# Loop peeling and ring-exact semaphore waits in the edge ranking and record writing stages

A Trainium2 kernel in raw Bass, reviewed for correctness before it was run.

## The reference

~~~python
import numpy as np
import jax
import jax.numpy as jnp
def _softmax(x, axis=-1):
    return jax.nn.softmax(x, axis=axis)
def _gelu(x):
    return jax.nn.gelu(x, approximate=True)
def _silu(x):
    return jax.nn.silu(x)
def _sigmoid(x):
    return jax.nn.sigmoid(x)
def _layernorm(x, axis=-1, eps=1e-05):
    m = jnp.mean(x, axis=axis, keepdims=True)
    v = jnp.var(x, axis=axis, keepdims=True)
    return (x - m) / jnp.sqrt(v + eps)
def _scatter_add(tgt, idx, src, axis=0):
    return tgt.at[idx].add(src)
def _segment_sum(src, seg, n):
    return jax.ops.segment_sum(src, seg, n)
kernel_name = 'mk_gnn_resnorm_d4_gnn_r8_bb08ed'
def setup_inputs(seed: int=0):
    np.random.seed(seed)
    _w = jnp.asarray
    def _rec_inputs():
        import jax
        import jax.numpy as jnp
        _gk = jax.random.key(seed)
        x = -8.776e-05 + 1 * jax.random.normal(jax.random.fold_in(_gk, 1), (1250, 512), jnp.float32)
        src = jax.random.randint(jax.random.fold_in(_gk, 2), (20000,), 0, 1250, jnp.int32)
        dst = jax.random.randint(jax.random.fold_in(_gk, 3), (20000,), 0, 1250, jnp.int32)
        _o = jnp.argsort(dst, stable=True)
        src = src[_o]
        dst = dst[_o]
        edge_type_2 = jax.random.randint(jax.random.fold_in(_gk, 15), (20000,), 0, 2, jnp.int32)
        edge_type_8 = jax.random.randint(jax.random.fold_in(_gk, 16), (20000,), 0, 8, jnp.int32)
        edge_weight = jax.random.uniform(jax.random.fold_in(_gk, 17), (20000,), jnp.float32, 0.0, 0.999999)
        return (x, src, dst, edge_type_2, edge_type_8, edge_weight)
    x, src, dst, edge_type_2, edge_type_8, edge_weight = _rec_inputs()
    def _L0_gnn_setup():
        import jax, jax.numpy as jnp
        import numpy as np
        N_NODES = 1250
        N_EDGES = 20000
        D_FEAT = 512
        OUT_CH = 512
        key = jax.random.key(seed)
        k1, k2, k3, k4 = jax.random.split(key, 4)
        x = jax.random.normal(k1, (N_NODES, D_FEAT), dtype=jnp.float32)
        edge_index = jax.random.randint(k2, (N_EDGES, 2), 0, N_NODES, dtype=jnp.int64)
        W = jax.random.normal(k3, (OUT_CH, 2 * D_FEAT), dtype=jnp.float32) / np.sqrt(2 * D_FEAT)
        b = jax.random.normal(k4, (OUT_CH,), dtype=jnp.float32) * 0.01
        return {'x': x, 'edge_index': edge_index, 'num_local_nodes': N_NODES, 'W': W, 'b': b}
    _L0_gnn_all = _L0_gnn_setup()
    _L0_gnn_in = {k: v for k, v in _L0_gnn_all.items() if k in ('W', 'b')}
    del _L0_gnn_all
    def _L1_gnn_setup():
        import jax, jax.numpy as jnp
        import numpy as np
        N, IN_DIM, H, D, E = (6250, 512, 8, 64, 100000)
        NEG_SLOPE = 0.2
        LN_EPS = 1e-05
        key = jax.random.key(seed)
        ks = jax.random.split(key, 8)
        x = jax.random.normal(ks[0], (N, IN_DIM), dtype=jnp.float32)
        edge_index = jax.random.randint(ks[1], (2, E), 0, N, dtype=jnp.int64)
        edge_type = jax.random.randint(ks[2], (E,), 0, 8, dtype=jnp.int64)
        edge_weight = jax.random.uniform(ks[3], (E,), dtype=jnp.float32)
        W = jax.random.normal(ks[4], (H * D, IN_DIM), dtype=jnp.float32) * (1.0 / np.sqrt(IN_DIM))
        a_src = jax.random.normal(ks[5], (H, D), dtype=jnp.float32) * (1.0 / np.sqrt(D))
        a_dst = jax.random.normal(ks[6], (H, D), dtype=jnp.float32) * (1.0 / np.sqrt(D))
        et_emb = jax.random.normal(ks[7], (8, H), dtype=jnp.float32)
        ln_gamma = jnp.ones((H * D,), dtype=jnp.float32)
        ln_beta = jnp.zeros((H * D,), dtype=jnp.float32)
        return {'x': x, 'edge_index': edge_index, 'edge_type': edge_type, 'edge_weight': edge_weight, 'W': W, 'a_src': a_src, 'a_dst': a_dst, 'et_emb': et_emb, 'ln_gamma': ln_gamma, 'ln_beta': ln_beta}
    _L1_gnn_all = _L1_gnn_setup()
    _L1_gnn_in = {k: v for k, v in _L1_gnn_all.items() if k in ('W', 'a_src', 'a_dst', 'et_emb', 'ln_gamma', 'ln_beta')}
    del _L1_gnn_all
    def _L2_gnn_setup():
        import jax, jax.numpy as jnp
        import numpy as np
        N_NODES = 1250
        N_EDGES = 20000
        IN_DIM = 512
        OUT_DIM = 512
        LN_EPS = 1e-05
        key = jax.random.key(seed)
        k_x, k_src, k_ws, k_wn = jax.random.split(key, 4)
        x = jax.random.normal(k_x, (N_NODES, IN_DIM), dtype=jnp.float32)
        edge_src = jax.random.randint(k_src, (N_EDGES,), 0, N_NODES, dtype=jnp.int32)
        edge_dst = jnp.repeat(jnp.arange(N_NODES, dtype=jnp.int32), N_EDGES // N_NODES)
        deg = jnp.full((N_NODES,), float(N_EDGES // N_NODES), dtype=jnp.float32)
        scale = 1.0 / np.sqrt(IN_DIM)
        W_self = jax.random.normal(k_ws, (OUT_DIM, IN_DIM), dtype=jnp.float32) * scale
        W_neigh = jax.random.normal(k_wn, (OUT_DIM, IN_DIM), dtype=jnp.float32) * scale
        bias = jnp.zeros((OUT_DIM,), dtype=jnp.float32)
        gamma = jnp.ones((OUT_DIM,), dtype=jnp.float32)
        beta = jnp.zeros((OUT_DIM,), dtype=jnp.float32)
        return {'x': x, 'edge_src': edge_src, 'edge_dst': edge_dst, 'deg': deg, 'W_self': W_self, 'W_neigh': W_neigh, 'bias': bias, 'gamma': gamma, 'beta': beta}
    _L2_gnn_all = _L2_gnn_setup()
    _L2_gnn_in = {k: v for k, v in _L2_gnn_all.items() if k in ('W_self', 'W_neigh', 'bias', 'gamma', 'beta')}
    del _L2_gnn_all
    def _L3_gnn_setup():
        import jax, jax.numpy as jnp
        import numpy as np
        NUM_RELATIONS = 2
        NUM_BASES = 30
        HIDDEN = 512
        N_NODES = 1250
        N_EDGES = 20000
        def rgcn_gate_layer(x, row, col, edge_type, basis, att, gate_w, root, bias):
            H = x.shape[1]
            w = jnp.einsum('rb,bio->rio', att, basis)
            x_j = x[col]
            msgs = []
            for r in range(NUM_RELATIONS):
                gate = jax.nn.sigmoid(x_j @ gate_w[r, :, 0])
                msgs.append(gate[:, None] * x_j @ w[r])
            msg = jnp.where((edge_type == 0)[:, None], msgs[0], msgs[1])
            agg = jax.ops.segment_sum(msg, row, num_segments=x.shape[0])
            return agg + x @ root + bias
        key = jax.random.key(seed)
        ks = jax.random.split(key, 16)
        H, R, B = (HIDDEN, NUM_RELATIONS, NUM_BASES)
        bound = 1.0 / np.sqrt(B * H)
        u = lambda k, shape: jax.random.uniform(k, shape, jnp.float32, -bound, bound)
        inp = {'x': jax.random.normal(ks[0], (N_NODES, H), jnp.float32), 'edge_index': jax.random.randint(ks[1], (2, N_EDGES), 0, N_NODES, jnp.int32), 'edge_type': jax.random.randint(ks[2], (N_EDGES,), 0, R, jnp.int32), 'basis1': u(ks[3], (B, H, H)), 'att1': u(ks[4], (R, B)), 'gate_w1': u(ks[5], (R, H, 1)), 'root1': u(ks[6], (H, H)), 'bias1': u(ks[7], (H,)), 'basis2': u(ks[8], (B, H, H)), 'att2': u(ks[9], (R, B)), 'gate_w2': u(ks[10], (R, H, 1)), 'root2': u(ks[11], (H, H)), 'bias2': u(ks[12], (H,))}
        return inp
    _L3_gnn_all = _L3_gnn_setup()
    _L3_gnn_in = {k: v for k, v in _L3_gnn_all.items() if k in ('basis1', 'att1', 'gate_w1', 'root1', 'bias1', 'basis2', 'att2', 'gate_w2', 'root2', 'bias2')}
    del _L3_gnn_all
    return {'x': x, 'src': src, 'dst': dst, 'edge_type_2': edge_type_2, 'edge_type_8': edge_type_8, 'edge_weight': edge_weight, 'L0_gnn_W': _L0_gnn_in['W'], 'L0_gnn_b': _L0_gnn_in['b'], 'L1_gnn_W': _L1_gnn_in['W'], 'L1_gnn_a_src': _L1_gnn_in['a_src'], 'L1_gnn_a_dst': _L1_gnn_in['a_dst'], 'L1_gnn_et_emb': _L1_gnn_in['et_emb'], 'L1_gnn_ln_gamma': _L1_gnn_in['ln_gamma'], 'L1_gnn_ln_beta': _L1_gnn_in['ln_beta'], 'L2_gnn_W_self': _L2_gnn_in['W_self'], 'L2_gnn_W_neigh': _L2_gnn_in['W_neigh'], 'L2_gnn_bias': _L2_gnn_in['bias'], 'L2_gnn_gamma': _L2_gnn_in['gamma'], 'L2_gnn_beta': _L2_gnn_in['beta'], 'L3_gnn_basis1': _L3_gnn_in['basis1'], 'L3_gnn_att1': _L3_gnn_in['att1'], 'L3_gnn_gate_w1': _L3_gnn_in['gate_w1'], 'L3_gnn_root1': _L3_gnn_in['root1'], 'L3_gnn_bias1': _L3_gnn_in['bias1'], 'L3_gnn_basis2': _L3_gnn_in['basis2'], 'L3_gnn_att2': _L3_gnn_in['att2'], 'L3_gnn_gate_w2': _L3_gnn_in['gate_w2'], 'L3_gnn_root2': _L3_gnn_in['root2'], 'L3_gnn_bias2': _L3_gnn_in['bias2']}
def reference(x, src, dst, edge_type_2, edge_type_8, edge_weight, L0_gnn_W, L0_gnn_b, L1_gnn_W, L1_gnn_a_src, L1_gnn_a_dst, L1_gnn_et_emb, L1_gnn_ln_gamma, L1_gnn_ln_beta, L2_gnn_W_self, L2_gnn_W_neigh, L2_gnn_bias, L2_gnn_gamma, L2_gnn_beta, L3_gnn_basis1, L3_gnn_att1, L3_gnn_gate_w1, L3_gnn_root1, L3_gnn_bias1, L3_gnn_basis2, L3_gnn_att2, L3_gnn_gate_w2, L3_gnn_root2, L3_gnn_bias2):
    import jax
    import jax.numpy as jnp
    def _L0_gnn_ref(x, edge_index, num_local_nodes, W, b):
        import jax, jax.numpy as jnp
        import numpy as np
        N_NODES = 1250
        N_EDGES = 20000
        D_FEAT = 512
        OUT_CH = 512
        src = edge_index[:, 0]
        tgt = edge_index[:, 1]
        x_i = x[src]
        x_j = x[tgt]
        x_ij = jnp.concatenate([x_i, x_j], axis=1)
        m_ij = jax.nn.relu(x_ij @ W.T + b)
        out = jax.ops.segment_sum(m_ij, src, num_segments=num_local_nodes)
        return out
    def _L1_gnn_ref(x, edge_index, edge_type, edge_weight, W, a_src, a_dst, et_emb, ln_gamma, ln_beta):
        import jax, jax.numpy as jnp
        import numpy as np
        N, IN_DIM, H, D, E = (6250, 512, 8, 64, 100000)
        NEG_SLOPE = 0.2
        LN_EPS = 1e-05
        n, h_, d_ = (x.shape[0], a_src.shape[0], a_src.shape[1])
        h = (x @ W.T).reshape(n, h_, d_)
        src, dst = (edge_index[0], edge_index[1])
        h_src = h[src]
        e_src = jnp.einsum('ehd,hd->eh', h_src, a_src)
        e_dst = jnp.einsum('ehd,hd->eh', h[dst], a_dst)
        e = jax.nn.leaky_relu(e_src + e_dst, NEG_SLOPE)
        e = e * (1.0 + et_emb[edge_type])
        e = e * edge_weight[:, None]
        e_max = jnp.zeros((n, h_), x.dtype).at[dst].max(e)
        e = jnp.exp(e - e_max[dst])
        e_sum = jnp.zeros((n, h_), x.dtype).at[dst].add(e)
        alpha = e / (e_sum[dst] + 1e-10)
        msg = h_src * alpha[:, :, None]
        out = jnp.zeros((n, h_, d_), x.dtype).at[dst].add(msg).reshape(n, h_ * d_)
        out = out + x
        mu = jnp.mean(out, axis=-1, keepdims=True)
        var = jnp.var(out, axis=-1, keepdims=True)
        return (out - mu) / jnp.sqrt(var + LN_EPS) * ln_gamma + ln_beta
    def _L2_gnn_ref(x, edge_src, edge_dst, deg, W_self, W_neigh, bias, gamma, beta):
        import jax, jax.numpy as jnp
        import numpy as np
        N_NODES = 1250
        N_EDGES = 20000
        IN_DIM = 512
        OUT_DIM = 512
        LN_EPS = 1e-05
        n = x.shape[0]
        h_self = jnp.einsum('nd,od->no', x, W_self)
        neigh_sum = jax.ops.segment_sum(x[edge_src], edge_dst, num_segments=n)
        neigh_mean = neigh_sum / jnp.maximum(deg, 1.0)[:, None]
        h_neigh = jnp.einsum('nd,od->no', neigh_mean, W_neigh)
        h = h_self + h_neigh + bias
        mu = jnp.mean(h, axis=-1, keepdims=True)
        var = jnp.mean(jnp.square(h - mu), axis=-1, keepdims=True)
        h = (h - mu) * jax.lax.rsqrt(var + LN_EPS)
        return h * gamma + beta
    def _L3_gnn_ref(x, edge_index, edge_type, basis1, att1, gate_w1, root1, bias1, basis2, att2, gate_w2, root2, bias2):
        import jax, jax.numpy as jnp
        import numpy as np
        NUM_RELATIONS = 2
        NUM_BASES = 30
        HIDDEN = 512
        N_NODES = 1250
        N_EDGES = 20000
        def rgcn_gate_layer(x, row, col, edge_type, basis, att, gate_w, root, bias):
            H = x.shape[1]
            w = jnp.einsum('rb,bio->rio', att, basis)
            x_j = x[col]
            msgs = []
            for r in range(NUM_RELATIONS):
                gate = jax.nn.sigmoid(x_j @ gate_w[r, :, 0])
                msgs.append(gate[:, None] * x_j @ w[r])
            msg = jnp.where((edge_type == 0)[:, None], msgs[0], msgs[1])
            agg = jax.ops.segment_sum(msg, row, num_segments=x.shape[0])
            return agg + x @ root + bias
        row, col = (edge_index[0], edge_index[1])
        h = jax.nn.relu(rgcn_gate_layer(x, row, col, edge_type, basis1, att1, gate_w1, root1, bias1))
        out = rgcn_gate_layer(h, row, col, edge_type, basis2, att2, gate_w2, root2, bias2)
        return out
    edge_index = jnp.stack([src, dst])
    edge_index_t = jnp.stack([src, dst], axis=1)
    deg = jnp.maximum(jax.ops.segment_sum(jnp.ones(dst.shape, jnp.float32), dst, num_segments=1250), 1.0)
    x = _layernorm(x + _L0_gnn_ref(x, edge_index_t, 1250, L0_gnn_W, L0_gnn_b), axis=-1)
    x = _layernorm(x + _L1_gnn_ref(x, edge_index, edge_type_8, edge_weight, L1_gnn_W, L1_gnn_a_src, L1_gnn_a_dst, L1_gnn_et_emb, L1_gnn_ln_gamma, L1_gnn_ln_beta), axis=-1)
    x = _layernorm(x + _L2_gnn_ref(x, src, dst, deg, L2_gnn_W_self, L2_gnn_W_neigh, L2_gnn_bias, L2_gnn_gamma, L2_gnn_beta), axis=-1)
    x = _layernorm(x + _L3_gnn_ref(x, edge_index, edge_type_2, L3_gnn_basis1, L3_gnn_att1, L3_gnn_gate_w1, L3_gnn_root1, L3_gnn_bias1, L3_gnn_basis2, L3_gnn_att2, L3_gnn_gate_w2, L3_gnn_root2, L3_gnn_bias2), axis=-1)
    return x
_drawn_inputs = setup_inputs
def setup_inputs(seed=0):
    import zlib
    import numpy as np
    out = dict(_drawn_inputs(seed))
    spreads = {'L1_gnn_ln_gamma': (1.0, 0.2),
     'L1_gnn_ln_beta': (0.0, 0.1),
     'L2_gnn_bias': (0.0, 0.1),
     'L2_gnn_gamma': (1.0, 0.2),
     'L2_gnn_beta': (0.0, 0.1)}
    factors = {'L0_gnn_b': 3.003,
     'L3_gnn_basis1': 8.0,
     'L3_gnn_att1': 8.0,
     'L3_gnn_gate_w1': 8.0,
     'L3_gnn_root1': 8.0,
     'L3_gnn_bias1': 8.0,
     'L3_gnn_basis2': 8.0,
     'L3_gnn_att2': 8.0,
     'L3_gnn_gate_w2': 8.0,
     'L3_gnn_root2': 7.226,
     'L3_gnn_bias2': 8.0}
    for name, (base, spread) in spreads.items():
        noise = np.random.default_rng([zlib.crc32(name.encode()), seed]).standard_normal(out[name].shape)
        drawn = base * np.exp(spread * noise) if base else spread * noise
        out[name] = jnp.asarray(drawn.astype(out[name].dtype))
    for name, factor in factors.items():
        out[name] = (out[name] * factor).astype(out[name].dtype)
    return out
~~~

## The kernel before

This version passed the check below.

Parts that the change does not touch are left out, as marked.

~~~python
import concourse.bass as bass
from concourse import mybir
from contextlib import ExitStack
import numpy as np
F32, BF16, I32 = mybir.dt.float32, mybir.dt.bfloat16, mybir.dt.int32
ALU, ACT, AX = mybir.AluOpType, mybir.ActivationFunctionType, mybir.AxisListType
P = 128
N, E, D = 1250, 20000, 512
NB = -(-N // P)
NP = NB * P
EP, T = 125, 160
GT = 16
HI, LO = NP // 32, 32
KO = HI + LO
PAIRS = E // 256 + NB
SLOTS = 2 * PAIRS
ROWS = SLOTS * P
RC = 8
LOC, COL1, COL2, COL3, COL4, ROW = 0, 1, 2, 3, 4, 7
H, DH = 8, 64
def stage_semaphores(nc, ctx, name):
    taken = []
    def give_back():
        nc.clear_and_free_semaphores(taken)
        nc.all_engine_barrier(sem_only=True)
    ctx.callback(give_back)
    def sem(what):
        taken.append(nc.alloc_semaphore(name=f"{name}_{what}_{nc.next_id()}"))
        return taken[-1]
    return sem
def chain(eng, sem):
    count = [0]
    def link(ins):
        count[0] += 1
        ins.then_inc(sem, 1)
        eng.wait_ge(sem, count[0])
    return link
def constants():
    m = np.arange(HI)
    c = {}
    c["ident"] = np.eye(P)
    e = np.arange(P)
    c["earlier"] = (e[None, :] < e[:, None]) * 1.0
    c["iota_hi"] = np.tile(np.arange(HI), (P, 1))
    c["iota_lo"] = np.tile(np.arange(LO), (P, 1))
    c["iota_p"] = np.tile(np.arange(P), (P, 1))
    c["pair_start"] = np.tile(np.arange(PAIRS) * 256, (P, 1))
    def rows40(a):
        out = np.zeros((P, a.shape[1]))
        out[:HI] = a
        return out
    c["same_block"] = rows40((m[:, None] // 4 == m[None, :] // 4) * 1.0)
    c["lower_in_block"] = rows40(((m[:, None] // 4 == m[None, :] // 4) & (m[:, None] < m[None, :])) * 1.0)
    c["first_of_lower_block"] = rows40(((m[:, None] % 4 == 0) & (m[:, None] // 4 < m[None, :] // 4)) * 1.0)
    c["block_head"] = rows40(((m % 4 == 0) & (m > 0))[:, None] * 1.0)
    cols, at = [], {}
    n = 0
    for k, v in c.items():
        at[k] = (n, n + v.shape[1])
        n += v.shape[1]
        cols.append(v)
    return np.concatenate(cols, 1).astype(np.float32), at
CONSTS, CAT = constants()
class Const:
    def __init__(self, tile, tileb):
        self.t, self.b = tile, tileb
    def f(self, name, parts=P):
        a, b = CAT[name]
        return self.t[0:parts, a:b]
def rank_edges(nc, name, C, identb, key, fields, rec, pair_block, row_major):
    with ExitStack() as ctx:
        sb = lambda n, s, d: ctx.enter_context(nc.sbuf_tensor(f"{name}_{n}", s, d))
# ... lines 73 to 83 left out
        rankto = sb("rank_to_tile", [EP, T], F32)
        tmp = sb("gather_tmp", [EP, GT, LO], F32)
        small = sb("small", [HI, 8], F32)
        smalli = sb("small_i", [HI, 2], I32)
# ... lines 88 to 90 left out
        with ExitStack() as c1:
            sem = stage_semaphores(nc, c1, name)
            pt = c1.enter_context(nc.psum_tensor(f"{name}_pT", [KO, 2, 8, 128], BF16))
            pc = c1.enter_context(nc.psum_tensor(f"{name}_pC", [HI, GT, LO], F32))
            pe_ = c1.enter_context(nc.psum_tensor(f"{name}_pE", [EP, 4, 4, 128], F32))
            s_dve = sem("dve_chain")
            onehots_ready = sem("onehots_ready")
            transposed, counted, moved = sem("transposed"), sem("counted"), sem("moved")
            compared, ranked = sem("compared"), sem("ranked")
            block = c1.enter_context(nc.Block())
            @block.vector
            def _(v):
                link = chain(v, s_dve)
                link(nc.vector.tensor_copy(ki[:, :], key))
                link(nc.vector.tensor_single_scalar(ti[:, :], ki[:, :], 5, ALU.logical_shift_right))
                link(nc.vector.tensor_copy(hif[:, :], ti[:, :]))
                link(nc.vector.tensor_single_scalar(ti[:, :], ki[:, :], 31, ALU.bitwise_and))
                link(nc.vector.tensor_copy(lof[:, :], ti[:, :]))
                for f, iota, a, n in ((hif, "iota_hi", 0, HI), (lof, "iota_lo", HI, LO)):
                    nc.vector.tensor_tensor(
                        onehot[:, :, a:a + n],
                        C.f(iota, EP).unsqueeze(1).to_broadcast([EP, T, n]),
                        f[:, :].unsqueeze(2).to_broadcast([EP, T, n]), ALU.is_equal,
                    ).then_inc(onehots_ready, 1)
                with v.Fori(0, T // GT) as g:
                    for u in range(GT):
                        if u % 4 == 0:
                            v.wait_ge(compared, g * 4 + (u // 4 + 1))
                        v.wait_ge(ranked, g * GT + max(u - 3, 0))
                        nc.vector.scalar_tensor_tensor(
                            eqtmp[:, u % 4, :], pe_[:, u // 4, u % 4, 0:EP], 2.0,
                            C.f("earlier", EP)[:, 0:EP], ALU.is_equal, ALU.mult,
                            accum_out=rankin[:, bass.ds(g * GT + u, 1)]).then_inc(ranked, 1)
            @block.tensor
            def _(pe):
                pe.wait_ge(onehots_ready, 2)
                with pe.Fori(0, T // GT) as g:
                    pe.wait_ge(moved, g * 3)
                    for u in range(GT):
                        ins = nc.tensor.transpose(
                            pt[:, u // 8, u % 8, 0:EP],
                            onehot[:, bass.ds(g * GT + u, 1), :].rearrange("p a n -> p (a n)"),
                            identb[0:EP, 0:EP])
                        if u % 8 == 7:
                            ins.then_inc(transposed, 1)
                    for u in range(GT):
                        oh = onehot[:, bass.ds(g * GT + u, 1), :].rearrange("p a n -> p (a n)")
                        ins = nc.tensor.matmul(pc[:, u, :], oh[:, 0:HI], oh[:, HI:KO],
                                               start=True, stop=True)
                    ins.then_inc(counted, 1)
                    pe.wait_ge(moved, g * 3 + 2)
                    pe.wait_ge(ranked, g * GT)
                    for u in range(GT):
                        oh = onehotT[:, bass.ds(g * GT + u, 1), :].rearrange("p a n -> p (a n)")
                        ins = nc.tensor.matmul(pe_[:, u // 4, u % 4, 0:EP], oh, oh, start=True, stop=True)
                        if u % 4 == 3:
                            ins.then_inc(compared, 1)
            @block.scalar
            def _(act):
                with act.Fori(0, T // GT) as g:
                    for w in range(2):
                        act.wait_ge(transposed, g * 2 + (w + 1))
                        nc.scalar.copy(
                            onehotT[:, bass.ds(g * GT + w * 8, 8), :], pt[:, w, :, 0:EP]).then_inc(moved, 1)
                    act.wait_ge(counted, g + 1)
                    nc.scalar.copy(cnt[:, :, bass.ds(g * GT, GT)].rearrange("p l t -> p t l"),
                                   pc[:, :, :]).then_inc(moved, 1)
        with ExitStack() as c1:
            sem = stage_semaphores(nc, c1, name)
            ps = c1.enter_context(nc.psum_tensor(f"{name}_pS", [HI, 4], F32))
            pp = c1.enter_context(nc.psum_tensor(f"{name}_pP", [1, PAIRS], F32))
            pg = c1.enter_context(nc.psum_tensor(f"{name}_pG", [EP, 2, GT, LO], F32))
            s_dve, summed = sem("dve_chain"), sem("summed")
            tot_ready, pads_ready, prefix_ready, pairs_ready = (
                sem("tot_ready"), sem("pads_ready"), sem("prefix_ready"), sem("pairs_ready"))
            gathered, taken, s_red = sem("gathered"), sem("taken"), sem("reduced")
            block = c1.enter_context(nc.Block())
            @block.vector
            def _(v):
# ... lines 170 to 191 left out
                nc.vector.tensor_copy(pair_block, pp[:, :])
                with v.Fori(0, T // GT // 2) as g:
                    for w in range(2):
                        v.wait_ge(gathered, g * 2 + (w + 1))
                        nc.vector.tensor_tensor(tmp[:, :, :], pg[:, w, :, :],
                                                onehot[:, bass.ds(g * 2 * GT + w * GT, GT), HI:KO],
                                                ALU.mult).then_inc(taken, 1)
                        v.wait_ge(taken, g * 2 + (w + 1))
                        nc.vector.tensor_reduce(rankto[:, bass.ds(g * 2 * GT + w * GT, GT)], tmp[:, :, :],
                                                AX.X, ALU.add).then_inc(s_red, 1)
                        v.wait_ge(s_red, g * 2 + (w + 1))
# ... lines 203 to 210 left out
                link(nc.vector.tensor_copy(rec[:, :, ROW:ROW + 1].bitcast(I32).rearrange("p t a -> p (t a)"),
                                           ki[:, :]))
                link(nc.vector.tensor_copy(ki[:, :], key))
                link(nc.vector.tensor_single_scalar(ti[:, :], ki[:, :], 127, ALU.bitwise_and))
                link(nc.vector.tensor_copy(rec[:, :, LOC], ti[:, :]))
                for col, f in fields:
                    link(nc.vector.tensor_copy(rec[:, :, col], f))
            @block.tensor
            def _(pe):
                pe.wait_ge(tot_ready, 1)
                total = inc[:, LO - 1, T - 1:T]
                nc.tensor.matmul(ps[:, 0:1], C.f("same_block", HI), total, start=True, stop=True
                                 ).then_inc(summed, 1)
                pe.wait_ge(pads_ready, 1)
                nc.tensor.matmul(ps[:, 1:2], C.f("lower_in_block", HI), total, start=True, stop=True)
                nc.tensor.matmul(ps[:, 2:3], C.f("first_of_lower_block", HI), small[:, 2:3],
                                 start=True, stop=True).then_inc(summed, 1)
                pe.wait_ge(pairs_ready, 1)
                nc.tensor.matmul(pp[:, :], C.f("block_head", HI), atleast[:, :], start=True, stop=True
                                 ).then_inc(summed, 1)
                pe.wait_ge(prefix_ready, 1)
                with pe.Fori(0, T // GT // 2) as g:
                    for w in range(2):
                        pe.wait_ge(taken, g * 2 + (w - 1) if w else g * 2)
                        for u in range(GT):
                            t = g * 2 * GT + (w * GT + u)
                            oh = onehotT[0:HI, bass.ds(t, 1), :].rearrange("p a n -> p (a n)")
                            nc.tensor.matmul(pg[:, w, u, :], oh, prea[:, :, bass.ds(t, 1)].rearrange("p l a -> p (l a)"),
                                             start=True, stop=False)
                            ins = nc.tensor.matmul(pg[:, w, u, :], oh, preb[:, :, bass.ds(t, 1)].rearrange("p l a -> p (l a)"),
                                                   start=False, stop=True)
                        ins.then_inc(gathered, 1)
def write_records(nc, name, rec, table, fill):
    RING = 8
    with ExitStack() as ctx:
        sem = stage_semaphores(nc, ctx, name)
        ring = ctx.enter_context(nc.sbuf_tensor(f"{name}_rec_ring", [EP, RING, RC], F32))
        filled, copied = sem("table_filled"), sem("rec_copied")
        checked = sem("checked")
        written = [sem(f"rec_written{k}") for k in range(RING)]
        block = ctx.enter_context(nc.Block())
        @block.sync
        def _(sp):
            sp.dma_start(table.rearrange("(p s) c -> p (s c)", p=P),
                         fill[:, :].rearrange("p (s c) -> p s c", c=RC).rearrange("p s c -> p (s c)")).then_inc(filled, 16)
            sp.wait_ge(filled, 16)
        @block.gpsimd
        def _(pool):
            pool.wait_ge(filled, 16)
            with pool.Fori(0, T // RING) as i:
                for k in range(RING):
                    pool.wait_ge(written[k], i * 16)
                    nc.gpsimd.tensor_copy(ring[:, k, :],
                                          rec[:, bass.ds(i * RING + k, 1), :].rearrange("p a c -> p (a c)")
                                          ).then_inc(copied, 1)
                    pool.wait_ge(copied, i * RING + (k + 1))
                    pool.sem_inc(checked, 1)
                    pool.indirect_dma_start(table, bass.IndirectOffsetOnAxis(ring[:, k, ROW:ROW + 1].bitcast(I32), 0),
                                            ring[:, k, :], None).then_inc(written[k], 16)
            for k in range(RING):
                pool.wait_ge(written[k], T // RING * 16)
def wait(eng, sem, value):
    if isinstance(value, int) and value <= 0:
        return
    eng.wait_ge(sem, value)
def peeled(eng, n, body):
    body(0)
    with eng.Fori(1, n) as i:
        body(i)
def flat(ap):
    return ap.rearrange("p a n -> p (a n)")
RINGP = 4
BODYP = 8
NSTEP = PAIRS // BODYP
def edge_pass(nc, name, C, tables, idx, loc, pair_block, acc, kind, weight=None, side=None):
    nt = len(tables)
    ns = {"weighted": H, "counted": 1}.get(kind, 0)
    with ExitStack() as ctx:
        sb = lambda n, s, d: ctx.enter_context(nc.sbuf_tensor(f"{name}_{n}", s, d))
        sem = stage_semaphores(nc, ctx, name)
        rows = sb("rows", [P, RINGP, 2, nt, D], F32)
        idxr = sb("idx_ring", [P, nt, 2, 8], I32)
        ohr = sb("onehot_ring", [P, 2, 2, P], F32)
        ps = ctx.enter_context(nc.psum_tensor(f"{name}_ps", [P, 2, D], F32))
        psn = ctx.enter_context(nc.psum_tensor(f"{name}_psn", [P, 2, D], F32)) if ns else None
        ones = sb("ones", [P, 1], F32) if kind == "counted" else None
        idx_copied, sent = sem("idx_copied"), sem("sent")
        got = [sem(f"got{q}") for q in range(RINGP)]
        zeroed, oh_ready, msg_ready, relu_done = sem("zeroed"), sem("oh_ready"), sem("msg_ready"), sem("relu_done")
        summed, added, nadded = sem("summed"), sem("added"), sem("nadded")
        block = ctx.enter_context(nc.Block())
        @block.gpsimd
        def _(pool):
            def step(i):
                for half in range(2):
                    for q in range(RINGP):
                        wait(pool, got[q], (i * 2 + (half - 1)) * (32 * nt))
                    for t in range(nt):
                        ins = nc.gpsimd.tensor_copy(idxr[:, t, half, :],
                                                    idx[t][:, bass.ds(i * 16 + half * 8, 8)])
                    ins.then_inc(idx_copied, 1)
                    pool.wait_ge(idx_copied, i * 2 + (half + 1))
                    for q in range(RINGP):
                        wait(pool, summed, i * BODYP + (half * 4 + q - 3))
                        pool.sem_inc(sent, 1)
                        for s in range(2):
                            for t in range(nt):
                                pool.indirect_dma_start(
                                    rows[:, q, s, t, :], None, tables[t],
                                    bass.IndirectOffsetOnAxis(idxr[:, t, half, q * 2 + s:q * 2 + s + 1], 0),
                                ).then_inc(got[q], 16)
            peeled(pool, NSTEP, step)
        @block.vector
        def _(v):
            link_sem = zeroed
            nc.vector.memset(acc[:, :, :], 0.0).then_inc(zeroed, 1)
            if ns:
                nc.vector.memset(side[:, :, :], 0.0).then_inc(zeroed, 1)
            if kind == "counted":
                nc.vector.memset(ones[:, :], 1.0).then_inc(zeroed, 1)
            v.wait_ge(zeroed, 1 + (ns > 0) + (kind == "counted"))
            def accumulate(i, m):
                j1 = i * BODYP + (m + 1)
                b = v.value_load(pair_block[0:1, bass.ds(i * BODYP + m, 1)], min_val=0, max_val=NB - 1)
                v.wait_ge(summed, j1)
                wait(v, added, i * BODYP + m)
                a = flat(acc[:, bass.ds(b, 1), :])
                nc.vector.tensor_tensor(a, ps[:, m % 2, :], a, ALU.add).then_inc(added, 1)
                if ns:
                    wait(v, nadded, i * BODYP + m)
                    a = flat(side[:, bass.ds(b, 1), :])
                    nc.vector.tensor_tensor(a, psn[:, m % 2, 0:ns], a, ALU.add).then_inc(nadded, 1)
            def step(i):
                for m in range(BODYP):
                    wait(v, summed, i * BODYP + (m - 1))
                    nc.vector.tensor_tensor(
                        ohr[:, m % 2, :, :],
# ... lines 348 to 361 left out
                    if m:
                        accumulate(i, m - 1)
                    elif not isinstance(i, int):
                        accumulate(i - 1, BODYP - 1)
            peeled(v, NSTEP, step)
            accumulate(NSTEP - 1, BODYP - 1)
        if kind == "relu_sum":
            @block.scalar
            def _(act):
                def step(i):
                    for m in range(BODYP):
                        act.wait_ge(msg_ready, i * BODYP + (m + 1))
                        r = rows[:, m % RINGP, :, 0, :]
                        nc.scalar.activation(r, r, ACT.Relu).then_inc(relu_done, 1)
                peeled(act, NSTEP, step)
        @block.tensor
        def _(pe):
            pe.wait_ge(zeroed, 1 + (ns > 0) + (kind == "counted"))
            def step(i):
                for m in range(BODYP):
                    j1 = i * BODYP + (m + 1)
# ... lines 383 to 386 left out
                    elif kind == "weighted":
                        pe.wait_ge(msg_ready, j1)
                    else:
                        pe.wait_ge(got[q], (i * 2 + (m // 4 + 1)) * (32 * nt))
                    wait(pe, added, i * BODYP + (m - 1))
                    if ns:
                        wait(pe, nadded, i * BODYP + (m - 1))
                    for s in range(2):
                        ins = nc.tensor.matmul(ps[:, m % 2, :], ohr[:, m % 2, s, :], rows[:, q, s, 0, :],
                                               start=s == 0, stop=s == 1)
                        if ns:
                            n = (weight[:, bass.ds(i * 16 + (m * 2 + s), 1), :].rearrange("p a h -> p (a h)")
                                 if kind == "weighted" else ones[:, :])
                            ins = nc.tensor.matmul(psn[:, m % 2, 0:ns], ohr[:, m % 2, s, :], n,
                                                   start=s == 0, stop=s == 1)
                    ins.then_inc(summed, 1)
            peeled(pe, NSTEP, step)
def layer_stats(link, nc, v, act_sem, dve_sem, src, S, n):
    for b in range(NB):
# ... lines 406 to 410 left out
def node_stage(nc, name, C, X, acc, S, pre, n_stats, weights, norm_src, save, gate=None):
    nw = len(weights)
    with ExitStack() as ctx:
        sb = lambda n, s, d: ctx.enter_context(nc.sbuf_tensor(f"{name}_{n}", s, d))
# ... lines 415 to 420 left out
        pt = ctx.enter_context(nc.psum_tensor(f"{name}_pT", [P, 4, P], F32))
        py = ctx.enter_context(nc.psum_tensor(f"{name}_pY", [P, 2, nw, D], F32))
        pgate = ctx.enter_context(nc.psum_tensor(f"{name}_pGate", [P, 2, 2], F32)) if gate is not None else None
# ... lines 424 to 435 left out
        def _(v):
# ... lines 437 to 439 left out
            def norm(b, k):
                wait(v, transposed, b - 1)
                wait(v, saved, b - 1)
                if norm_src is not None:
                    nc.vector.tensor_scalar(xn[:, k, :], flat(norm_src[:, bass.ds(b, 1), :]),
                                            S["mv"][:, bass.ds(b, 1), 0], S["rstd"][:, bass.ds(b, 1)],
                                            ALU.subtract, ALU.mult).then_inc(normed, 1)
                else:
                    nc.vector.tensor_copy(xn[:, k, :], flat(X[:, bass.ds(b, 1), :])).then_inc(normed, 1)
                v.wait_ge(normed, b + 1)
                if save:
                    nc.vector.tensor_copy(flat(X[:, bass.ds(b, 1), :]), xn[:, k, :]).then_inc(saved, 1)
                else:
                    v.sem_inc(saved, 1)
            def finish(b, k, rounds):
                v.wait_ge(multiplied, b + 1)
                if set(on_dve) & set(tabled):
                    wait(v, stored[k], rounds * (16 * len(tabled)))
                for w in on_dve:
                    _, kind, (bias, keep) = weights[w]
                    o = yr[:, k, w, :] if kind == "bias_table" else flat(keep[:, bass.ds(b, 1), :])
                    ins = nc.vector.tensor_tensor(o, py[:, k, w, :], bias, ALU.add)
                if on_dve:
                    ins.then_inc(dve_out, 1)
                for w in attend:
                    v.wait_ge(act_out, b + 1)
                    for n, (vec, est) in enumerate(weights[w][2]):
                        wait(v, s_tmp, b * 4 + 2 * n)
                        nc.vector.tensor_tensor(tmp[:, :], yr[:, k, w, :], vec, ALU.mult).then_inc(s_tmp, 1)
                        v.wait_ge(s_tmp, b * 4 + (2 * n + 1))
# ... lines 470 to 473 left out
                    v.sem_inc(dve_out, 1)
            def step(i):
                for k in range(2):
                    norm(i * 2 + k, k)
                    if k or not isinstance(i, int):
                        finish(i * 2 + (k - 1), 1 - k, i if k else i - 1)
            peeled(v, NB // 2, step)
            finish(NB - 1, 1, NB // 2 - 1)
        @block.tensor
        def _(pe):
            def turn(b, k):
                pe.wait_ge(normed, b + 1)
                wait(pe, xcopied, b)
                for c in range(4):
                    ins = nc.tensor.transpose(pt[:, c, :], xn[:, k, c * P:(c + 1) * P], C.f("ident"))
                ins.then_inc(transposed, 1)
            def multiply(b, k):
                pe.wait_ge(xcopied, b + 1)
                if n_dve:
                    wait(pe, dve_out, b - 1)
                wait(pe, act_out, b - 1)
                for w in range(nw):
                    for c in range(4):
                        ins = nc.tensor.matmul(py[:, k, w, :], xt[:, k, c, :], weights[w][0][:, c, :],
                                               start=c == 0, stop=c == 3)
                if gate is not None:
                    wait(pe, gated, b)
                    for c in range(4):
                        ins = nc.tensor.matmul(pgate[:, k, :], xt[:, k, c, :], gate[:, c, :],
                                               start=c == 0, stop=c == 3)
                ins.then_inc(multiplied, 1)
            def step(i):
                for k in range(2):
                    turn(i * 2 + k, k)
                    if k or not isinstance(i, int):
                        multiply(i * 2 + (k - 1), 1 - k)
            peeled(pe, NB // 2, step)
            multiply(NB - 1, 1)
        @block.scalar
        def _(act):
# ... lines 514 to 516 left out
            def copy_x(b, k):
                act.wait_ge(transposed, b + 1)
                wait(act, multiplied, b - 1)
                nc.scalar.copy(xt[:, k, :, :], pt[:, :, :]).then_inc(xcopied, 1)
            def finish(b, k, rounds):
# ... lines 522 to 525 left out
                if on_act:
                    wait(act, stored[k], rounds * (16 * len(tabled)))
                for w in on_act:
                    _, kind, extra = weights[w]
                    scale = gates[:, k, extra:extra + 1] if kind == "gated" else 1.0
                    ins = nc.scalar.activation(yr[:, k, w, :], py[:, k, w, :], ACT.Copy, scale=scale)
                ins.then_inc(act_out, 1)
            def step(i):
                for k in range(2):
                    copy_x(i * 2 + k, k)
                    if k or not isinstance(i, int):
                        finish(i * 2 + (k - 1), 1 - k, i if k else i - 1)
            peeled(act, NB // 2, step)
            finish(NB - 1, 1, NB // 2 - 1)
        @block.sync
        def _(sp):
            with sp.Fori(0, NB // 2) as i:
                for k in range(2):
                    b = i * 2 + k
# ... lines 545 to 552 left out
def transpose_weights(nc, name, C, pairs):
    n = len(pairs)
    with ExitStack() as ctx:
        sem = stage_semaphores(nc, ctx, name)
        raw = ctx.enter_context(nc.sbuf_tensor(f"{name}_raw", [P, 2, 4, D], F32))
        pt = ctx.enter_context(nc.psum_tensor(f"{name}_pT", [P, 2, 4, P], F32))
# ... lines 559 to 562 left out
        def _(sp):
            for m, (w, _) in enumerate(pairs):
                wait(sp, turned, (m - 1) * 4)
                sp.dma_start(raw[:, m % 2, :, :], w.rearrange("(c p) i -> p c i", p=P)).then_inc(loaded[m % 2], 16)
            for k in range(min(n, 2)):
                sp.wait_ge(loaded[k], (n + 1 - k) // 2 * 16)
        @block.tensor
        def _(pe):
            for m in range(n):
                pe.wait_ge(loaded[m % 2], (m // 2 + 1) * 16)
                for ic in range(4):
                    g = m * 4 + ic
                    wait(pe, copied, g - 1)
                    for oc in range(4):
                        ins = nc.tensor.transpose(pt[:, g % 2, oc, :], raw[:, m % 2, oc, ic * P:(ic + 1) * P],
# ... lines 578 to 586 left out
BASES, REL = 30, 2
BCH = 4
BW = 4096
BN = D * D // BCH // BW
def contract_basis(nc, name, basis, att, wtab):
    K = BCH * BASES
    with ExitStack() as ctx:
        sb = lambda n, s, d: ctx.enter_context(nc.sbuf_tensor(f"{name}_{n}", s, d))
# ... lines 595 to 598 left out
        ps = ctx.enter_context(nc.psum_tensor(f"{name}_ps", [P, 4, D], F32))
        zeroed, mixed = sem("zeroed"), sem("mixed")
        loaded = [sem(f"loaded{k}") for k in range(2)]
        stored = [sem(f"stored{k}") for k in range(2)]
        used, moved = sem("used"), sem("moved")
        src = basis.rearrange("b i o -> b (i o)").rearrange("b (c f) -> c b f", c=BCH)
        dst = wtab.rearrange("(r c) f -> (r c) f", c=BCH)
        block = ctx.enter_context(nc.Block())
        @block.sync
        def _(sp):
            sp.wait_ge(zeroed, 1)
            with nc.allow_non_contiguous_dma("60 attention weights, once"):
                for c in range(BCH):
                    for r in range(REL):
                        sp.dma_start(mix[c * BASES:(c + 1) * BASES, r * BCH + c:r * BCH + c + 1],
                                     att[r:r + 1, :].rearrange("r b -> b r")).then_inc(mixed, 16)
            def step(i):
                for k in range(2):
                    wait(sp, used, (i * 2 + (k - 1)) * 2)
                    for c in range(BCH):
                        sp.dma_start(piece[c * BASES:(c + 1) * BASES, k, :],
                                     src[c, :, bass.ds((i * 2 + k) * BW, BW)]).then_inc(loaded[k], 16)
            peeled(sp, BN // 2, step)
        @block.vector
        def _(v):
            nc.vector.memset(mix[:, :], 0.0).then_inc(zeroed, 1)
        @block.tensor
        def _(pe):
            pe.wait_ge(mixed, 16 * BCH * REL)
            def step(i):
                for k in range(2):
                    pe.wait_ge(loaded[k], (i + 1) * (16 * BCH))
                    for s in range(2):
                        n = i * 4 + (k * 2 + s)
                        wait(pe, moved, n - 3)
                        for q in range(4):
                            f = (s * 4 + q) * D
# ... lines 636 to 638 left out
                        ins.then_inc(used, 1)
            peeled(pe, BN // 2, step)
        @block.scalar
        def _(act):
            def step(i):
                for k in range(2):
                    wait(act, stored[k], i * 64)
                    for s in range(2):
                        act.wait_ge(used, i * 4 + (k * 2 + s + 1))
                        nc.scalar.copy(wout[:, k, s, :], ps[:, k * 2 + s, :]).then_inc(moved, 1)
                    act.wait_ge(moved, i * 4 + (k * 2 + 2))
                    for q in range(4):
                        act.dma_start(
                            dst[:, bass.ds((i * 2 + k) * BW, BW)].rearrange("r (s f) -> r s f", s=2)[:, :, q * D:(q + 1) * D],
                            wout[32 * q:32 * q + REL * BCH, k, :, :]).then_inc(stored[k], 16)
            peeled(act, BN // 2, step)
            for k in range(2):
                act.wait_ge(stored[k], BN // 2 * 64)
def attention_weights(nc, name, C, table, es_t, ed_t, emb, exd):
    with ExitStack() as ctx:
        sb = lambda n, s, d: ctx.enter_context(nc.sbuf_tensor(f"{name}_{n}", s, d))
# ... lines 660 to 675 left out
        pr = ctx.enter_context(nc.psum_tensor(f"{name}_pr", [H, 4, P], F32))
        pc = ctx.enter_context(nc.psum_tensor(f"{name}_pc", [P, 2, H], F32))
# ... lines 678 to 697 left out
        @block.gpsimd
        def _(pool):
            pool.wait_ge(idx_ready, 1)
            def step(i):
                for half in range(2):
                    wait(pool, landed[half], i * (16 * 16))
                    nc.gpsimd.tensor_copy(idxr[:, half, :, :], idx[:, :, bass.ds(i * 16 + half * 8, 8)]
                                          ).then_inc(idx_copied, 1)
                    wait(pool, out_copied, i * 4 + (half * 2))
                    pool.wait_ge(idx_copied, i * 2 + (half + 1))
                    pool.sem_inc(sent, 1)
                    for s in range(8):
                        for t, tab in enumerate((es_t, ed_t)):
                            pool.indirect_dma_start(
                                gr[:, half, t, s, :], None, tab,
                                bass.IndirectOffsetOnAxis(idxr[:, half, t, s:s + 1], 0)).then_inc(landed[half], 16)
            peeled(pool, SLOTS // 16, step)
        @block.scalar
        def _(act):
            def step(i):
                for half in range(2):
                    act.wait_ge(landed[half], (i + 1) * 256)
                    for t, o in enumerate((es, ed)):
                        nc.scalar.copy(o[:, bass.ds(i * 16 + half * 8, 8), :], gr[:, half, t, :, :]).then_inc(out_copied, 1)
            peeled(act, SLOTS // 16, step)
            act.wait_ge(exp_in, 1)
            nc.scalar.activation(es[:, :, :].rearrange("p s h -> p h s"), e[:, :, :], ACT.Exp).then_inc(exd_ready, 1)
        @block.vector
        def _(v):
# ... lines 727 to 754 left out
            link(nc.vector.tensor_tensor(t1[:, :, :], hs(es), hs(ed), ALU.add))
            link(nc.vector.scalar_tensor_tensor(t2[:, :, :], t1[:, :, :], 0.2, t1[:, :, :], ALU.mult, ALU.max))
            link(nc.vector.tensor_tensor(t2[:, :, :], t2[:, :, :], fac[:, :, :], ALU.mult))
            link(nc.vector.tensor_tensor(e[:, :, :], t2[:, :, :],
                                         recs[:, :, COL4].unsqueeze(1).to_broadcast([P, H, SLOTS]), ALU.mult))
            def forward(src, out):
                link(nc.vector.tensor_tensor_scan(flat(out[:, :, :]), flat(same[:, :, :]), flat(src[:, :, :]), 0.0,
                                                  ALU.mult, ALU.max))
            def backward(src, out):
                link(nc.vector.tensor_tensor_scan(flat(out[:, :, :])[:, ::-1], flat(same_n[:, :, :])[:, ::-1],
# ... lines 765 to 798 left out
def gnn(nc, ins, consts, out):
    dram = lambda n, s: nc.dram_tensor(n, s, F32, kind="Internal").ap()
# ... lines 801 to 804 left out
    VECS = ["L0_gnn_b", "L1_gnn_ln_gamma", "L1_gnn_ln_beta", "L2_gnn_bias", "L2_gnn_gamma", "L2_gnn_beta",
            "L3_gnn_bias1", "L3_gnn_bias2", "L1_gnn_a_src", "L1_gnn_a_dst"]
    with ExitStack() as top:
        keep = lambda n, s, d: top.enter_context(nc.sbuf_tensor(n, s, d))
        C = Const(keep("const_table", [P, CONSTS.shape[1]], F32), None)
# ... lines 810 to 813 left out
        with ExitStack() as ctx:
            sb = lambda n, s, d: ctx.enter_context(nc.sbuf_tensor(n, s, d))
# ... lines 816 to 855 left out
        V = {n: vec[:, k, :] for k, n in enumerate(VECS)}
        W = [keep(f"weights{n}", [P, 4, D], F32) for n in range(3)]
        gate_w = keep("gate_w", [P, 2, 4, REL], F32)
        S = {"bn": keep("bn", [P, NB, 6], F32), "mv": keep("mv", [P, NB, 2], F32), "var": keep("var", [P, NB], F32),
# ... lines 860 to 864 left out
        with ExitStack() as ctx:
            sem = stage_semaphores(nc, ctx, "load")
            recs = ctx.enter_context(nc.sbuf_tensor("recs_in", [P, 2, SLOTS, RC], F32))
# ... lines 868 to 1009 left out
_INS = ["x", "src", "dst", "edge_type_2", "edge_type_8", "edge_weight", "L0_gnn_W", "L0_gnn_b", "L1_gnn_W",
# ... lines 1011 to 1014 left out
def kernel(**inputs):
# ... lines 1016 to 1021 left out
    consts = nc.dram_tensor("constants", CONSTS.shape, _mybir.dt.float32, kind="ExternalInput").ap()
    for name in _INS:
        a = _np.ascontiguousarray(inputs[name])
        arrays[f"in_{name}"] = a
        aps[name] = nc.dram_tensor(f"in_{name}", a.shape, _mybir.dt.from_np(a.dtype), kind="ExternalInput").ap()
    out = nc.dram_tensor("out", (N, D), _mybir.dt.float32, kind="ExternalOutput").ap()
# ... lines 1028 to 1031 left out
~~~

## The change

Four of the ranking and record-writing loops move to the same peeled form as the later stages: trip 0 is emitted with plain integers and the rest run in a hardware loop. On trip 0 the waits that need nothing disappear, because `wait` drops integer values of zero or less. Two waits in later trips are also loosened to the exact depth of the ring they protect, so that the engines overlap across a trip boundary. The helpers `wait` and `peeled` move up to where the first user needs them, and an unused name is removed.

~~~diff
--- before.py
+++ after.py
@@ -34,8 +34,16 @@
         count[0] += 1
         ins.then_inc(sem, 1)
         eng.wait_ge(sem, count[0])
     return link
+def wait(eng, sem, value):
+    if isinstance(value, int) and value <= 0:
+        return
+    eng.wait_ge(sem, value)
+def peeled(eng, n, body):
+    body(0)
+    with eng.Fori(1, n) as i:
+        body(i)
 def constants():
     m = np.arange(HI)
     c = {}
     c["ident"] = np.eye(P)
@@ -111,22 +119,23 @@
                         onehot[:, :, a:a + n],
                         C.f(iota, EP).unsqueeze(1).to_broadcast([EP, T, n]),
                         f[:, :].unsqueeze(2).to_broadcast([EP, T, n]), ALU.is_equal,
                     ).then_inc(onehots_ready, 1)
-                with v.Fori(0, T // GT) as g:
+                def step(g):
                     for u in range(GT):
                         if u % 4 == 0:
                             v.wait_ge(compared, g * 4 + (u // 4 + 1))
-                        v.wait_ge(ranked, g * GT + max(u - 3, 0))
+                        wait(v, ranked, g * GT + (u - 3))
                         nc.vector.scalar_tensor_tensor(
                             eqtmp[:, u % 4, :], pe_[:, u // 4, u % 4, 0:EP], 2.0,
                             C.f("earlier", EP)[:, 0:EP], ALU.is_equal, ALU.mult,
                             accum_out=rankin[:, bass.ds(g * GT + u, 1)]).then_inc(ranked, 1)
+                peeled(v, T // GT, step)
             @block.tensor
             def _(pe):
                 pe.wait_ge(onehots_ready, 2)
-                with pe.Fori(0, T // GT) as g:
-                    pe.wait_ge(moved, g * 3)
+                def step(g):
+                    wait(pe, moved, g * 3)
                     for u in range(GT):
                         ins = nc.tensor.transpose(
                             pt[:, u // 8, u % 8, 0:EP],
                             onehot[:, bass.ds(g * GT + u, 1), :].rearrange("p a n -> p (a n)"),
@@ -138,14 +147,15 @@
                         ins = nc.tensor.matmul(pc[:, u, :], oh[:, 0:HI], oh[:, HI:KO],
                                                start=True, stop=True)
                     ins.then_inc(counted, 1)
                     pe.wait_ge(moved, g * 3 + 2)
-                    pe.wait_ge(ranked, g * GT)
+                    wait(pe, ranked, g * GT)
                     for u in range(GT):
                         oh = onehotT[:, bass.ds(g * GT + u, 1), :].rearrange("p a n -> p (a n)")
                         ins = nc.tensor.matmul(pe_[:, u // 4, u % 4, 0:EP], oh, oh, start=True, stop=True)
                         if u % 4 == 3:
                             ins.then_inc(compared, 1)
+                peeled(pe, T // GT, step)
             @block.scalar
             def _(act):
                 with act.Fori(0, T // GT) as g:
                     for w in range(2):
@@ -228,19 +238,20 @@
                 pe.wait_ge(pairs_ready, 1)
                 nc.tensor.matmul(pp[:, :], C.f("block_head", HI), atleast[:, :], start=True, stop=True
                                  ).then_inc(summed, 1)
                 pe.wait_ge(prefix_ready, 1)
-                with pe.Fori(0, T // GT // 2) as g:
+                def step(g):
                     for w in range(2):
-                        pe.wait_ge(taken, g * 2 + (w - 1) if w else g * 2)
+                        wait(pe, taken, g * 2 + (w - 1))
                         for u in range(GT):
                             t = g * 2 * GT + (w * GT + u)
                             oh = onehotT[0:HI, bass.ds(t, 1), :].rearrange("p a n -> p (a n)")
                             nc.tensor.matmul(pg[:, w, u, :], oh, prea[:, :, bass.ds(t, 1)].rearrange("p l a -> p (l a)"),
                                              start=True, stop=False)
                             ins = nc.tensor.matmul(pg[:, w, u, :], oh, preb[:, :, bass.ds(t, 1)].rearrange("p l a -> p (l a)"),
                                                    start=False, stop=True)
                         ins.then_inc(gathered, 1)
+                peeled(pe, T // GT // 2, step)
 def write_records(nc, name, rec, table, fill):
     RING = 8
     with ExitStack() as ctx:
         sem = stage_semaphores(nc, ctx, name)
@@ -256,28 +267,21 @@
             sp.wait_ge(filled, 16)
         @block.gpsimd
         def _(pool):
             pool.wait_ge(filled, 16)
-            with pool.Fori(0, T // RING) as i:
+            def step(i):
                 for k in range(RING):
-                    pool.wait_ge(written[k], i * 16)
+                    wait(pool, written[k], i * 16)
                     nc.gpsimd.tensor_copy(ring[:, k, :],
                                           rec[:, bass.ds(i * RING + k, 1), :].rearrange("p a c -> p (a c)")
                                           ).then_inc(copied, 1)
                     pool.wait_ge(copied, i * RING + (k + 1))
                     pool.sem_inc(checked, 1)
                     pool.indirect_dma_start(table, bass.IndirectOffsetOnAxis(ring[:, k, ROW:ROW + 1].bitcast(I32), 0),
                                             ring[:, k, :], None).then_inc(written[k], 16)
+            peeled(pool, T // RING, step)
             for k in range(RING):
                 pool.wait_ge(written[k], T // RING * 16)
-def wait(eng, sem, value):
-    if isinstance(value, int) and value <= 0:
-        return
-    eng.wait_ge(sem, value)
-def peeled(eng, n, body):
-    body(0)
-    with eng.Fori(1, n) as i:
-        body(i)
 def flat(ap):
     return ap.rearrange("p a n -> p (a n)")
 RINGP = 4
 BODYP = 8
@@ -321,9 +325,8 @@
                                 ).then_inc(got[q], 16)
             peeled(pool, NSTEP, step)
         @block.vector
         def _(v):
-            link_sem = zeroed
             nc.vector.memset(acc[:, :, :], 0.0).then_inc(zeroed, 1)
             if ns:
                 nc.vector.memset(side[:, :, :], 0.0).then_inc(zeroed, 1)
             if kind == "counted":
~~~

## The check

The check is the build for the chip, then a run in the instruction-level simulator with its race detector on. The run must end, and the outputs must be finite and agree with the reference within bounds. The ways it can end:

A. it passes
B. a data race: two accesses to the same memory (SBUF, PSUM or DRAM) that nothing orders, a PSUM bank conflict among them
C. a semaphore race: a wait that different increments can meet, or an increment or clear that is not ordered with a wait and can change what the wait sees
D. deadlock or hang: instructions wait on each other for ever, whether the build finds the cycle, the simulator stops, or the run times out
E. NaN or inf turns up in an output or on the way
F. wrong values: finite, but they differ from the reference by more than the check allows
G. a read of memory that was never written or still holds another tile's data, or an access out of bounds
H. the build refuses the kernel: no space, an operand or instruction that the hardware rules do not allow, or a check of the builder such as low-precision accumulation
I. the chip stops the program with an error

## The review, before the run

Two waits really become weaker: `ranked` on the vector engine and `taken` on the tensor engine. The others only lose a wait for zero on trip 0.

**`pg` and `taken` (least trust).** `pg` is `[EP, 2, GT, LO]` F32, so each half is 16·32·4 = 2048 bytes, the size of one bank.
- Number the uses n = 2g + w. PE's write n reuses the half that vector read n−2 took, so it needs `taken` ≥ n−1. The new `wait(pe, taken, g * 2 + (w - 1))` is exactly that.
- n=0 and n=1 give −1 and 0 and are dropped. n=2 waits for 1, n=3 for 2, n=8 for 7 and n=9 for 8.
- The old code waited for 2g at both w. The new overlap is therefore PE writing `pg[:, 0]` while the vector engine still reads `pg[:, 1]`.
- The Trainium skill's PSUM page makes two engines in one bank and quadrant a collision, so the halves must lie in different banks. The old code already let PE write half 1 while half 0 was read: at w=1 it waited only for 2g, which does not cover read 2g. Any shared bank would have been exposed there too.
- Each `start=True`/`stop=True` pair is issued back to back, so a later bank-wide flag clear cannot cut an open sum.
- The vector side still waits `gathered` ≥ n+1 before reading, and `tmp` stays guarded by `taken` and `s_red`. There is no cycle: write n needs only read n−2.

**`eqtmp` and `ranked`.** The ring has four slots. Instruction n = 16g + u overwrites the slot of n−4 and needs `ranked` ≥ n−3, which is `g * GT + (u - 3)`.
- On trip 0, u=0..3 are dropped and u=4 waits for 1. On trip 1, u=0 waits for 13, which covers instruction 12, the last user of slot 0.
- The old wait for g·16 at u=0..3 was stricter than the ring needs. `rankin` columns are all distinct, and `eqtmp` is only a scratch output here.

**`pe_`.** Four halves of 4·128·4 = 2048 bytes, one bank each. PE rewrites them only after `wait(pe, ranked, g * GT)`, so every read of the previous trip is done. The vector engine reads group u//4 after `compared` ≥ 4g + u//4 + 1. PE increments `compared` four times a trip.

**`pt`, `pc`, `onehotT`.** `wait(pe, moved, g * 3)` matches three scalar increments a trip, and `moved` ≥ 3g+2 still precedes reads of `onehotT`. The scalar loop stays `Fori(0, T // GT)` with unchanged targets: `transposed` 2g+w+1 and `counted` g+1. PE's increments remain two and one per trip, over ten trips.

**`write_records`.** Slot k on trip i waits for `written[k]` ≥ 16i. Each slot has its own semaphore with one DMA in flight, so no other DMA's partial increments can satisfy the wait. `copied` ≥ 8i+k+1 still orders the copy before the indirect DMA. The final wait is 20·16 = 320, equal to 20 DMAs of 16.

**Trip counts.** `peeled` runs body(0), then 1..n−1. That gives 10, 10, 5 and 20 bodies, the same as the old loops. No partner engine's total changes.

**Build.** `bass.ds` with plain integers followed by `rearrange` is already used in `edge_pass` on its peeled trip. The form `"p l a -> p (l a)"` on `prea` has the same steps and counts as in the dynamic case. Negative addends on a loop register also exist there (`i * BODYP + (m - 1)` at m=0). `wait` and `peeled` are module functions defined before use, and every `peeled` call sits outside its `step`.

**Semaphore clears.** These still follow the block's end in `stage_semaphores`. The last four `ranked` increments were never waited on by the vector engine before either.

**Numerics and uninitialised reads.** Operands, order of sums and written regions are identical.

Chances: A 93%, B 3%, C 1%, D 1%, E 0.3%, F 0.5%, G 0.4%, H 0.6%, I 0.2%.

Forecast: A

## The result

The version passed the check.

## Which parts matter

Each of these was run through the same check:

- the change without its part at lines 270 to 325 (from `for k in range(RING):`) of the kernel before: deadlocked ("DeadlockException: Deadlock detected! / simulate(): machine quiescent with 5 timeline(s) still parked — deadlock: /   core 0 I-1642: parked on SemWait { wait: SyncWait { sync_type: semaphore, id: 103, ant_name: Some("src_rec_written0_1622"), wait_mode: sem_ge_imm, wait_value: Some(320), wait_reg: None }, receive_overhead_ns: 8 }")

## Why

The version passes because every moved wait still names at least the count its buffer needs, and because each new `step` is called once by `peeled` over the old number of trips.

**`pg` between tensor and vector engine.** This is the wait that admits new overlap. Number the writes n = 2g + w.
- Write n reuses the half read by use n−2, and `taken` is raised once per read by the `tensor_tensor` that reads `pg`. The wait must therefore be n−1, and `wait(pe, taken, g * 2 + (w - 1))` is that number.
- The values are −1 and 0 on trip 0, both dropped, then 1, 2, 3, and so on up to 8 on the last of five trips.
- A constant one lower would let write 2 start with read 0 unfinished in the same half. A constant two higher would make write 0 wait for read 0, which itself waits for write 0. Neither was run.
- Each half is 16·32·4 = 2048 bytes. The old form at w=1 waited for 2g, so PE could already write half 1 while half 0 was being read. The new overlap uses the same two regions with the roles swapped.

**`eqtmp` and `ranked`.** Four slots mean that instruction n must wait for n−3, and `wait(v, ranked, g * GT + (u - 3))` gives this.
- On trip 1 the first value is 13, so no register wait is ever negative. Had the plain `Fori` been kept with this formula, trip 0 would have asked for −3; not run.
- The relaxation frees nothing in practice. At u=0 of trip g the vector engine first waits for `compared` ≥ 4g+1. PE raises that only after `wait(pe, ranked, g * GT)`, so all 16g earlier instructions are already done.
- The same PE wait protects `pe_`.

**`onehotT`, `pt` and `pc`.** Scalar raises `moved` three times per trip. `wait(pe, moved, g * 3)` and `pe.wait_ge(moved, g * 3 + 2)` keep their old values. Only the always-true waits for zero on trip 0 are gone.

**`write_records`.** Each slot has its own semaphore. Trip i waits for 16·i, and 20 trips of 16 give the 320 of the final wait.

The run with a part left out tests this last stage. That part holds the line `peeled(pool, T // RING, step)`, the removal of the old copies of `wait` and `peeled`, and the removal of `link_sem`. Without it, `step` is defined but never called, and the duplicate helpers are harmless.
- In code order, the increment `.then_inc(written[k], 16)` stands inside `step`, and the waiter `pool.wait_ge(written[k], T // RING * 16)` stands after it.
- Since `step` never runs, nothing raises the semaphore. The tool shows exactly that wait parked: `src_rec_written0_1622` with `wait_value: Some(320)`.
- This is a missing producer, not a cycle.

**What is not settled.** No run isolates the two loosened waits or shows how close they are to failing. That the four parked timelines other than the printed one were merely waiting for this stage is likely, but the message as printed shows only one of the five. Whether the change saves time is not shown.

## On a chip

The new overlap has PE writing one half of `pg` while the vector engine reads the other, and the Trainium skill's PSUM page says the chip does not arbitrate two engines in one bank and quadrant: it raises an error and data can go wrong. The halves are one bank's size by the code's shapes, but the allocator's placement is not printed; no chip run is shown.

## The review in hindsight

The forecast was right. The deciding step was numbering the `pg` uses: "PE's write n reuses the half that vector read n−2 took, so it needs `taken` ≥ n−1", followed by concrete values. The total "20·16 = 320, equal to 20 DMAs of 16" is also the very number on which the reduced run parked.

One statement was incomplete: "Two waits really become weaker: `ranked` on the vector engine and `taken` on the tensor engine." The first is weaker only as written. `v.wait_ge(compared, g * 4 + (u // 4 + 1))` at u=0 cannot pass until PE has passed `wait(pe, ranked, g * GT)`, so all earlier `ranked` increments have happened. Only `taken` opens new overlap. The omission erred toward caution and did not affect the verdict. A small slip stands beside it: "The old wait for g·16 at u=0..3 was stricter than the ring needs" holds for u=0..2, but at u=3 the ring needs exactly 16g.

The review counted trips but did not name what a missing `peeled` call would do. The reduced run shows it: the body is silently absent, and the next wait on its increments hangs.

## What to carry to other kernels

When a `with Fori` body becomes a nested function, check that each one is actually called and on the right engine: the run without the `peeled` line built, then hung on the first wait for the body's increments. When a wait is loosened to a ring's depth, number the uses across trips from 0; where each release raises the semaphore by one and releases come in order, compute the needed count as use number minus depth plus one, and compare it with the formula on the first two trips. Where the ring lies in PSUM and two engines then overlap, also check that the slots lie in different banks.
